# Keeping the layer 2 input weights resident, cutting the layer 3 recurrent weights during the first recurrence turn, and reassigning the first turn's residual work

A Trainium2 kernel in raw Bass, reviewed for correctness before it was run.

## The reference

~~~python
import numpy as np
import jax
import jax.numpy as jnp
def _softmax(x, axis=-1):
    return jax.nn.softmax(x, axis=axis)
def _gelu(x):
    return jax.nn.gelu(x, approximate=True)
def _silu(x):
    return jax.nn.silu(x)
def _sigmoid(x):
    return jax.nn.sigmoid(x)
def _layernorm(x, axis=-1, eps=1e-05):
    m = jnp.mean(x, axis=axis, keepdims=True)
    v = jnp.var(x, axis=axis, keepdims=True)
    return (x - m) / jnp.sqrt(v + eps)
def _scatter_add(tgt, idx, src, axis=0):
    return tgt.at[idx].add(src)
def _segment_sum(src, seg, n):
    return jax.ops.segment_sum(src, seg, n)
kernel_name = 'mk_cond_resid_d4_seqx_r2_74f21f'
def setup_inputs(seed: int=0):
    np.random.seed(seed)
    _w = jnp.asarray
    def _rec_inputs():
        import jax
        import jax.numpy as jnp
        _rk = jax.random.key(seed)
        x = -0.0002928 + 1 * jax.random.normal(jax.random.fold_in(_rk, 1), (2, 2048, 512), jnp.float32)
        _lenS = 2048 - jax.random.randint(jax.random.fold_in(_rk, 7), (2,), 0, max(1, 2048 // 4) + 1, jnp.int32)
        _lenS2 = 2048 - jax.random.randint(jax.random.fold_in(_rk, 8), (2,), 0, max(1, 2048 // 4) + 1, jnp.int32)
        cond_1024 = -0.00356592 + 0.997978 * jax.random.normal(jax.random.fold_in(_rk, 11), (2, 512), jnp.float32)
        return (x, cond_1024)
    x, cond_1024 = _rec_inputs()
    def _L0_cond_setup():
        import jax, jax.numpy as jnp
        import numpy as np
        B, T, D = (128, 32, 512)
        ADA, INTER, RANK = (512, 512, 8)
        LN_EPS = 1e-05
        def _layernorm(x, g, b):
            mu = jnp.mean(x, axis=-1, keepdims=True)
            var = jnp.var(x, axis=-1, keepdims=True)
            return (x - mu) * jax.lax.rsqrt(var + LN_EPS) * g + b
        key = jax.random.key(seed)
        ks = jax.random.split(key, 9)
        return {'x': jax.random.normal(ks[0], (B, T, D), dtype=jnp.float32), 'ada_emb': jax.random.normal(ks[1], (B, ADA), dtype=jnp.float32), 'base_layer': jax.random.normal(ks[2], (D, D), dtype=jnp.float32), 'w1': jax.random.normal(ks[3], (ADA, INTER), dtype=jnp.float32) * 0.02, 'b1': jnp.zeros((INTER,), dtype=jnp.float32), 'w2': jax.random.normal(ks[4], (INTER, 2 * D * RANK), dtype=jnp.float32) * 0.02, 'b2': jnp.zeros((2 * D * RANK,), dtype=jnp.float32), 'ln_g': jnp.ones((ADA,), dtype=jnp.float32), 'ln_b': jnp.zeros((ADA,), dtype=jnp.float32)}
    _L0_cond_all = _L0_cond_setup()
    _L0_cond_in = {k: v for k, v in _L0_cond_all.items() if k in ('base_layer', 'w1', 'b1', 'w2', 'b2', 'ln_g', 'ln_b')}
    del _L0_cond_all
    def _L1_cond_setup():
        import jax, jax.numpy as jnp
        import numpy as np
        B, S, I, H = (16, 1024, 512, 512)
        key = jax.random.key(seed)
        ks = jax.random.split(key, 6)
        scale_ih = 1.0 / np.sqrt(I)
        scale_hh = 1.0 / np.sqrt(H)
        return {'x': jax.random.normal(ks[0], (B, S, I), dtype=jnp.float32), 'hx': jax.random.normal(ks[1], (B, H), dtype=jnp.float32), 'W_ih': jax.random.normal(ks[2], (H, I), dtype=jnp.float32) * scale_ih, 'W_hh': jax.random.normal(ks[3], (H, H), dtype=jnp.float32) * scale_hh, 'b_ih': jax.random.normal(ks[4], (H,), dtype=jnp.float32) * scale_ih, 'b_hh': jax.random.normal(ks[5], (H,), dtype=jnp.float32) * scale_hh}
    _L1_cond_all = _L1_cond_setup()
    _L1_cond_in = {k: v for k, v in _L1_cond_all.items() if k in ('W_ih', 'W_hh', 'b_ih', 'b_hh')}
    del _L1_cond_all
    def _L2_cond_setup():
        import jax, jax.numpy as jnp
        import numpy as np
        D = 512
        H = 512
        key = jax.random.key(seed)
        k1, k2, k3, k4 = jax.random.split(key, 4)
        x = jax.random.normal(k1, (32, 256, D), dtype=jnp.float32)
        h0 = jax.random.normal(k2, (32, H), dtype=jnp.float32)
        Wx = jax.random.normal(k3, (D, 4 * H), dtype=jnp.float32) / jnp.sqrt(float(D))
        Wh = jax.random.normal(k4, (H, 4 * H), dtype=jnp.float32) / jnp.sqrt(float(H))
        b = jnp.zeros((4 * H,), dtype=jnp.float32)
        return {'x': x, 'h0': h0, 'Wx': Wx, 'Wh': Wh, 'b': b}
    _L2_cond_all = _L2_cond_setup()
    _L2_cond_in = {k: v for k, v in _L2_cond_all.items() if k in ('Wx', 'Wh', 'b')}
    del _L2_cond_all
    def _L3_cond_setup():
        import jax, jax.numpy as jnp
        import numpy as np
        import math
        D = 512
        H = 512
        key = jax.random.key(seed)
        k1, k2, k3, k4 = jax.random.split(key, 4)
        x = jax.random.normal(k1, (64, 256, D), dtype=jnp.float32)
        h0 = jax.random.normal(k2, (64, H), dtype=jnp.float32)
        Wx = jax.random.normal(k3, (D, 4 * H), dtype=jnp.float32) / math.sqrt(D)
        Wh = jax.random.normal(k4, (H, 4 * H), dtype=jnp.float32) / math.sqrt(H)
        b = jnp.zeros((4 * H,), dtype=jnp.float32)
        return {'x': x, 'h0': h0, 'Wx': Wx, 'Wh': Wh, 'b': b}
    _L3_cond_all = _L3_cond_setup()
    _L3_cond_in = {k: v for k, v in _L3_cond_all.items() if k in ('Wx', 'Wh', 'b')}
    del _L3_cond_all
    return {'x': x, 'cond_1024': cond_1024, 'L0_cond_base_layer': _L0_cond_in['base_layer'], 'L0_cond_w1': _L0_cond_in['w1'], 'L0_cond_b1': _L0_cond_in['b1'], 'L0_cond_w2': _L0_cond_in['w2'], 'L0_cond_b2': _L0_cond_in['b2'], 'L0_cond_ln_g': _L0_cond_in['ln_g'], 'L0_cond_ln_b': _L0_cond_in['ln_b'], 'L1_cond_W_ih': _L1_cond_in['W_ih'], 'L1_cond_W_hh': _L1_cond_in['W_hh'], 'L1_cond_b_ih': _L1_cond_in['b_ih'], 'L1_cond_b_hh': _L1_cond_in['b_hh'], 'L2_cond_Wx': _L2_cond_in['Wx'], 'L2_cond_Wh': _L2_cond_in['Wh'], 'L2_cond_b': _L2_cond_in['b'], 'L3_cond_Wx': _L3_cond_in['Wx'], 'L3_cond_Wh': _L3_cond_in['Wh'], 'L3_cond_b': _L3_cond_in['b']}
def reference(x, cond_1024, L0_cond_base_layer, L0_cond_w1, L0_cond_b1, L0_cond_w2, L0_cond_b2, L0_cond_ln_g, L0_cond_ln_b, L1_cond_W_ih, L1_cond_W_hh, L1_cond_b_ih, L1_cond_b_hh, L2_cond_Wx, L2_cond_Wh, L2_cond_b, L3_cond_Wx, L3_cond_Wh, L3_cond_b):
    import jax
    import jax.numpy as jnp
    def _L0_cond_ref(x, ada_emb, base_layer, w1, b1, w2, b2, ln_g, ln_b):
        import jax, jax.numpy as jnp
        import numpy as np
        B, T, D = (128, 32, 512)
        ADA, INTER, RANK = (512, 512, 8)
        LN_EPS = 1e-05
        def _layernorm(x, g, b):
            mu = jnp.mean(x, axis=-1, keepdims=True)
            var = jnp.var(x, axis=-1, keepdims=True)
            return (x - mu) * jax.lax.rsqrt(var + LN_EPS) * g + b
        b, t, d = x.shape
        ae = _layernorm(ada_emb, ln_g, ln_b)
        h = jax.nn.gelu(ae @ w1 + b1, approximate=False)
        xw = h @ w2 + b2
        x_a, x_b = jnp.split(xw, 2, axis=-1)
        x_a = x_a.reshape(b, d, RANK)
        x_b = x_b.reshape(b, d, RANK)
        layer = base_layer[None, :, :] + jnp.einsum('bdr,bkr->bdk', x_a, x_b)
        out = jnp.einsum('btc,bco->bto', x, layer)
        return x + out
    def _L1_cond_ref(x, hx, W_ih, W_hh, b_ih, b_hh):
        import jax, jax.numpy as jnp
        import numpy as np
        B, S, I, H = (16, 1024, 512, 512)
        h_term = hx @ W_hh.T + b_hh + b_ih
        x_term = jnp.einsum('bsi,hi->bsh', x, W_ih)
        out = jnp.tanh(x_term + h_term[:, None, :])
        return out
    def _L2_cond_ref(x, h0, Wx, Wh, b):
        import jax, jax.numpy as jnp
        import numpy as np
        D = 512
        H = 512
        Hdim = h0.shape[1]
        x_proj = jnp.einsum('ntd,df->ntf', x, Wx) + b
        def step(carry, xp_t):
            prev_h, prev_c = carry
            h_bar = xp_t + prev_h @ Wh
            i = jax.nn.sigmoid(h_bar[:, 0:Hdim])
            f = jax.nn.sigmoid(h_bar[:, Hdim:2 * Hdim])
            o = jax.nn.sigmoid(h_bar[:, 2 * Hdim:3 * Hdim])
            g = jnp.tanh(h_bar[:, 3 * Hdim:4 * Hdim])
            next_c = f * prev_c + i * g
            next_h = o * jnp.tanh(next_c)
            return ((next_h, next_c), next_h)
        c0 = jnp.zeros_like(h0)
        xs = jnp.swapaxes(x_proj, 0, 1)
        _, hs = jax.lax.scan(step, (h0, c0), xs)
        return jnp.swapaxes(hs, 0, 1)
    def _L3_cond_ref(x, h0, Wx, Wh, b):
        import jax, jax.numpy as jnp
        import numpy as np
        import math
        D = 512
        H = 512
        Hdim = h0.shape[1]
        xW = jnp.einsum('ntd,dk->ntk', x, Wx) + b
        c0 = jnp.zeros_like(h0)
        def step(carry, xw_t):
            prev_h, prev_c = carry
            a = xw_t + prev_h @ Wh
            i = jax.nn.sigmoid(a[:, :Hdim])
            f = jax.nn.sigmoid(a[:, Hdim:2 * Hdim])
            o = jax.nn.sigmoid(a[:, 2 * Hdim:3 * Hdim])
            g = jnp.tanh(a[:, 3 * Hdim:])
            next_c = f * prev_c + i * g
            next_h = o * jnp.tanh(next_c)
            return ((next_h, next_c), next_h)
        xW_t = jnp.swapaxes(xW, 0, 1)
        _, hs = jax.lax.scan(step, (h0, c0), xW_t)
        hn = jnp.swapaxes(hs, 0, 1)
        return hn
    x = x + _L0_cond_ref(x, cond_1024, L0_cond_base_layer, L0_cond_w1, L0_cond_b1, L0_cond_w2, L0_cond_b2, L0_cond_ln_g, L0_cond_ln_b)
    x = x + _L1_cond_ref(x, cond_1024, L1_cond_W_ih, L1_cond_W_hh, L1_cond_b_ih, L1_cond_b_hh)
    x = x + _L2_cond_ref(x, cond_1024, L2_cond_Wx, L2_cond_Wh, L2_cond_b)
    x = x + _L3_cond_ref(x, cond_1024, L3_cond_Wx, L3_cond_Wh, L3_cond_b)
    return x
_drawn_inputs = setup_inputs
def setup_inputs(seed=0):
    import zlib
    import numpy as np
    out = dict(_drawn_inputs(seed))
    spreads = {'L0_cond_b1': (0.0, 0.452),
     'L0_cond_b2': (0.0, 0.1),
     'L0_cond_ln_g': (1.0, 0.6),
     'L0_cond_ln_b': (0.0, 0.8),
     'L2_cond_b': (0.0, 2.0),
     'L3_cond_b': (0.0, 2.0)}
    factors = {'L1_cond_W_hh': 23.226,
     'L1_cond_b_ih': 64.0,
     'L1_cond_b_hh': 64.0,
     'L2_cond_Wx': 9.331,
     'L2_cond_Wh': 64.0,
     'L3_cond_Wx': 9.471,
     'L3_cond_Wh': 64.0}
    for name, (base, spread) in spreads.items():
        noise = np.random.default_rng([zlib.crc32(name.encode()), seed]).standard_normal(out[name].shape)
        drawn = base * np.exp(spread * noise) if base else spread * noise
        out[name] = jnp.asarray(drawn.astype(out[name].dtype))
    for name, factor in factors.items():
        out[name] = (out[name] * factor).astype(out[name].dtype)
    return out
~~~

## The kernel before

This version passed the check below.

Parts that the change does not touch are left out, as marked.

~~~python
from contextlib import ExitStack
import concourse.bass as bass
from concourse import mybir
F32 = mybir.dt.float32
BF16 = mybir.dt.bfloat16
ALU = mybir.AluOpType
ACT = mybir.ActivationFunctionType
AXX = mybir.AxisListType.X
P = 128
NB = 2
T = 2048
D = 512
NJ = 4
NH = 4
C = 32
RANK = 8
NG = 4
NM = NG * NH
EPS = 1e-5
PARTS = 3
ROWS = PARTS * NB
HB = NH * NB
GB = NM * NB
DMA = 16
TILE = 256
NTILE = T // TILE
TCOL = NB * TILE
HALF = NTILE // 2
CH = 64
NCH = T // CH
CCOL = NB * CH
QB = 512 // CCOL
NQ = NM // QB
assert QB == NH
LATE = HALF * TILE // CH
KEEP_WARM = 12
def block_cols(ap, h):
    return ap[:, P * h:P * h + P]
def upper(ap):
    names = " ".join("abcd"[:len(ap.shape) - 2])
    last = f"p {names} (n two) -> p {names} n two"
    return ap.bitcast(BF16).rearrange(last, two=2)[(slice(None),) * len(ap.shape) + (1,)]
class Memory:
    def __init__(self, nc, ctx):
        self.nc, self.ctx = nc, ctx
    def sb(self, name, shape, dt=F32):
        return self.ctx.enter_context(self.nc.sbuf_tensor(name, shape, dt))
    def ps(self, name):
        return self.ctx.enter_context(self.nc.psum_tensor(name, [P, 512], F32))
    def sem(self, name):
        return self.ctx.enter_context(self.nc.semaphore(name))
def load_blocked(eng, dst, src, sem):
    eng.dma_start(dst, src.rearrange("(h q) n -> q h n", q=P)).then_inc(sem, DMA)
def load_bias(eng, dst, src, sem):
    v = src.rearrange("(m q o) -> q m o", q=P, o=1)
    eng.dma_start(dst.rearrange("p (m o) -> p m o", o=1), v, allow_slow_non_contiguous=True).then_inc(sem, DMA)
def condition(nc, ins, keep, xw_dram):
    ident, cond_t, layer, wih_t, hterm = keep["ident"], keep["cond_t"], keep["layer"], keep["wih_t"], keep["hterm"]
    W2N = 1024
    NPIECE = 2 * D * RANK // W2N
    NW2 = 3
    with ExitStack() as ctx:
# ... lines 63 to 99 left out
        J_COND, J_AE, J_HID, J_TR, J_TERM, J_XW = 1, 2, 3, 4, 12, 13
        J_LAYER = J_XW + 2 * NPIECE
        V = {}
        with nc.Block() as block:
            @block.vector
            def _(dve):
                count = [0]
                def done(step, label=None):
                    step.then_inc(s_dve, 1)
                    count[0] += 1
                    if label:
                        V[label] = count[0]
                def chained(step, label=None):
                    done(step, label)
                    dve.wait_ge(s_dve, count[0])
# ... lines 115 to 156 left out
            def _(sp):
                sp.dma_start(cond[:, :], ins["cond"]).then_inc(s_ln, DMA)
                for dst, src in ((ln_g, ins["ln_g"]), (ln_b, ins["ln_b"])):
                    for b in range(NB):
                        sp.dma_start(dst[b:b + 1, :], src.rearrange("(o d) -> o d", o=1)).then_inc(s_ln, DMA)
                load_blocked(sp, w1[:, :, :], ins["w1"], s_w1)
                load_bias(sp, b1_t[:, :], ins["b1"], s_w1)
# ... lines 164 to 178 left out
            @block.gpsimd
            def _(pool):
                pool.memset(ident[:, :], 0.0).then_inc(s_pool, 1)
                pool.memset(hid_t[:, :, :], 0.0).then_inc(s_pool, 1)
                pool.wait_ge(s_pool, 2)
                pool.affine_select(out=ident[:, :], in_=ident[:, :], compare_op=ALU.not_equal, fill=1.0,
                                   base=0, pattern=[[-1, P]], channel_multiplier=1).then_inc(s_pool, 1)
# ... lines 186 to 253 left out
def front(nc, ins, keep, x1_dram, xp_dram, first, project, pool_stream=None):
    ident, layer, wih_t, hterm, bias = keep["ident"], keep["layer"], keep["wih_t"], keep["hterm"], keep["bias"][0]
    TR = TILE // P
    with ExitStack() as ctx:
        m = Memory(nc, ctx)
        rows = [m.sb(f"rows{i}_{first}", [P, NB, TR, D]) for i in range(2)]
        x_t = m.sb(f"x_t_{first}", [P, NH, TCOL])
        sum_t = m.sb(f"sum_t_{first}", [P, NH, TCOL])
        x0_t = m.sb(f"x0_t_{first}", [P, NH, TCOL])
        tanh_t = m.sb(f"tanh_t_{first}", [P, NH, TCOL])
        x1_t = m.sb(f"x1_t_{first}", [P, NH, NB, TILE])
        if project:
            wx = m.sb("wx2", [P, NH, NG * D])
            xp = m.sb("xp_stage", [P, TILE, GB])
        NBANK = 4
        bank = [m.ps(f"pbank{i}_{first}") for i in range(NBANK)]
        s_wx = m.sem(f"p_wx_{first}")
        s_rows = [m.sem(f"p_rows{i}_{first}") for i in range(2)]
        s_x1st = m.sem(f"p_x1st_{first}")
        s_xpst = m.sem(f"p_xpst_{first}")
        s_pe = m.sem(f"p_pe_{first}")
        s_act = m.sem(f"p_act_{first}")
        s_dve = m.sem(f"p_dve_{first}")
        J_T, J_L0, J_L1, J_XP = 0, NH, 2 * NH, 3 * NH
        JOBS = 3 * NH + (NM if project else 0)
        STEPS = 3 * NH + (NM // 2 if project else 0)
        assert JOBS % NBANK == 0
        def evacuated(k):
            if k < J_L0:
                return s_act, k + 1
            if k < J_L1:
                return s_dve, 2 * (k - J_L0) + 1
            if k < J_XP:
                return s_act, NH + 2 * (k - J_L1) + 2
            mblk = k - J_XP
            return (s_act if mblk % 2 else s_dve), 3 * NH + mblk // 2 + 1
        def at(u, per_tile, n):
            return u * per_tile + (per_tile + n)
        with nc.Block() as block:
            @block.sync
            def _(sp):
                def load_rows(u):
                    for b in range(NB):
                        src = ins["x"][b, bass.ds((first + u) * TILE, TILE), :].rearrange("(r p) d -> p r d", p=P)
                        sp.dma_start(rows[u % 2][:, b, :, :], src).then_inc(s_rows[u % 2], DMA)
                load_rows(0)
                if project:
                    load_blocked(sp, wx[:, :, :], ins["Wx2"], s_wx)
                for u in range(1, HALF):
                    if u >= 2:
                        sp.wait_ge(s_pe, at(u - 2, JOBS, J_L0))
                    load_rows(u)
                sp.wait_ge(s_x1st, (HALF + 1) * DMA)
                if project:
                    sp.wait_ge(s_xpst, (HALF + 1) * DMA)
            if pool_stream:
                block.gpsimd(pool_stream)
            @block.tensor
            def _(pe):
                pe.sem_inc(s_pe, JOBS)
                with pe.Fori(0, HALF // 2) as v:
                    for k in range(2):
                        u = 2 * v + k
                        def bank_of(job):
                            s, n = evacuated((job - NBANK) % JOBS)
                            pe.wait_ge(s, at(u, STEPS, n - (STEPS if job < NBANK else 0)))
                            return bank[job % NBANK]
                        pe.wait_ge(s_rows[k], v * (NB * DMA) + NB * DMA)
                        for h in range(NH):
# ... lines 323 to 326 left out
                            mm.then_inc(s_pe, 1)
                        pe.wait_ge(s_act, at(u, STEPS, NH))
                        for ho in range(NH):
                            to = bank_of(J_L0 + ho)
# ... lines 331 to 335 left out
                            mm.then_inc(s_pe, 1)
                        pe.wait_ge(s_dve, at(u, STEPS, 2 * NH))
                        for ho in range(NH):
                            to = bank_of(J_L1 + ho)
# ... lines 340 to 343 left out
                        if project:
                            pe.wait_ge(s_dve, at(u, STEPS, 3 * NH))
                            pe.wait_ge(s_wx, DMA)
                            for mblk in range(NM):
# ... lines 348 to 357 left out
            def _(act):
# ... lines 359 to 361 left out
                with act.Fori(0, HALF // 2) as v:
                    for k in range(2):
# ... lines 364 to 373 left out
                        if project:
                            act.wait_ge(s_xpst, u * DMA + DMA)
                            for mblk in range(1, NM, 2):
                                act.wait_ge(s_pe, at(u, JOBS, J_XP + mblk + 1))
                                act.activation(xp_block(mblk),
                                               bank[(J_XP + mblk) % NBANK][:, :].rearrange("p (b t) -> p b t", b=NB),
                                               ACT.Identity, bias=bias[:, mblk:mblk + 1]).then_inc(s_act, 1)
                        act.wait_ge(s_dve, at(u, STEPS, STEPS))
                        act.wait_ge(s_act, at(u, STEPS, STEPS))
                        act.dma_start(x1_dram[:, :, :, bass.ds((first + u) * TILE, TILE)], x1_t[:, :, :, :]).then_inc(s_x1st, DMA)
                        if project:
                            act.dma_start(xp_dram[:, bass.ds((first + u) * TILE, TILE), :], xp[:, :, :]).then_inc(s_xpst, DMA)
            @block.vector
            def _(dve):
                dve.sem_inc(s_dve, STEPS)
                with dve.Fori(0, HALF // 2) as v:
                    for k in range(2):
                        u = 2 * v + k
                        for h in range(NH):
                            dve.wait_ge(s_pe, at(u, JOBS, J_L0 + h + 1))
                            dve.tensor_tensor(sum_t[:, h, :], bank[(J_L0 + h) % NBANK][:, :], x_t[:, h, :],
                                              ALU.add).then_inc(s_dve, 1)
                            dve.wait_ge(s_dve, at(u, STEPS, 2 * h + 1))
                            dve.tensor_tensor(x0_t[:, h, :], sum_t[:, h, :], x_t[:, h, :], ALU.add).then_inc(s_dve, 1)
                        dve.wait_ge(s_x1st, u * DMA + DMA)
                        for h in range(NH):
                            dve.wait_ge(s_act, at(u, STEPS, NH + 2 * h + 2))
                            dve.tensor_tensor(x1_t[:, h, :, :], x0_t[:, h, :].rearrange("p (b t) -> p b t", b=NB),
                                              tanh_t[:, h, :].rearrange("p (b t) -> p b t", b=NB),
                                              ALU.add).then_inc(s_dve, 1)
                        if project:
                            dve.wait_ge(s_xpst, u * DMA + DMA)
                            for mblk in range(0, NM, 2):
                                dve.wait_ge(s_pe, at(u, JOBS, J_XP + mblk + 1))
                                dve.tensor_scalar(xp_block(mblk),
                                                  bank[(J_XP + mblk) % NBANK][:, :].rearrange("p (b t) -> p b t", b=NB),
                                                  bias[:, mblk:mblk + 1], None, ALU.add).then_inc(s_dve, 1)
def cut_weights(nc, ins, keep, ctx):
    m = Memory(nc, ctx)
    raw = [m.sb(f"raw{i}", [P, NG * D]) for i in range(2)]
    rest = m.sb("rest", [P, NG * D])
    s_raw = [m.sem(f"w_raw{i}") for i in range(2)]
    s_cut = m.sem("w_cut")
    STEPS = 4
    pieces = [(l, h) for l in range(2) for h in range(NH)]
    def by_tile(ap):
        return ap.rearrange("p (m j c) -> p j m c", m=NM, j=NJ)
    def stream(pool):
        def load(k):
            l, h = pieces[k]
            pool.dma_start(raw[k % 2][:, :], ins["Wh"][l][P * h:P * h + P, :]).then_inc(s_raw[k % 2], DMA)
        load(0)
        for k, (l, h) in enumerate(pieces):
            w, to = raw[k % 2], keep["wh"][l]
            if k:
                pool.wait_ge(s_cut, STEPS * k)
            if k + 1 < len(pieces):
                load(k + 1)
            pool.wait_ge(s_raw[k % 2], (k // 2 + 1) * DMA)
            pool.tensor_tensor(rest[:, :], w[:, :], upper(w[:, :]), ALU.subtract).then_inc(s_cut, 1)
            pool.tensor_copy(to[:, h, 0], by_tile(upper(w[:, :]))).then_inc(s_cut, 1)
            pool.wait_ge(s_cut, STEPS * k + 1)
            pool.tensor_copy(to[:, h, 1], by_tile(upper(rest[:, :]))).then_inc(s_cut, 1)
            pool.tensor_tensor(to[:, h, 2], by_tile(rest[:, :]), by_tile(upper(rest[:, :])),
                               ALU.subtract).then_inc(s_cut, 1)
    return stream
def recurrence(nc, ins, keep, x1_dram, xp_dram, out):
    ident, cond_t, (bias2, bias3) = keep["ident"], keep["cond_t"], keep["bias"]
    L2, L3 = 0, 1
    with ExitStack() as ctx:
        m = Memory(nc, ctx)
        wh = keep["wh"]
        wx = [m.sb(f"wxr{l}", [P, NH, NG * D]) for l in (L2, L3)]
        xp = keep["xp"]
        x1, x2, x2_before, y = (keep["chunks"][:, i] for i in range(4))
        y_rows = m.sb("y_rows", [CCOL, D])
        gates_t = [m.sb(f"gates_t{l}", [P, NM, NB + C]) for l in (L2, L3)]
        pre = [m.sb(f"pre{l}", [P, GB]) for l in (L2, L3)]
        sig = [m.sb(f"sig{l}", [P, 3 * HB]) for l in (L2, L3)]
        gc = [m.sb(f"gc{l}", [P, 2 * HB]) for l in (L2, L3)]
        prod = [m.sb(f"prod{l}", [P, 2 * HB]) for l in (L2, L3)]
        tanh_c = [m.sb(f"tanh_c{l}", [P, HB]) for l in (L2, L3)]
        state = [m.sb(f"state{l}", [P, NH, ROWS]) for l in (L2, L3)]
        gates = [m.ps(f"gates{l}") for l in (L2, L3)]
        bias_cols = m.sb("bias_cols", [P, NQ, QB * CCOL])
        bank = [m.ps(f"rbank{i}") for i in range(NQ)]
        rows = m.ps("rrows")
        unused = m.ps("runused")
        names = ("mm", "xp", "trans", "pre", "sig", "g", "prod", "c", "tanh", "h", "r1", "r2", "res")
        S = [{n: m.sem(f"r{l}_{n}") for n in names} for l in (L2, L3)]
        s_wx2 = [m.sem(f"r_wx2_{g}") for g in range(NG)]
        s_wx3 = m.sem("r_wx3")
        s_init = m.sem("r_init")
        s_bias = m.sem("r_bias")
        s_xp = m.sem("r_xp")
        s_q = m.sem("r_q")
        s_qd = m.sem("r_qd")
        s_keep = m.sem("r_keep")
        s_yt = m.sem("r_yt")
        s_yr = m.sem("r_yr")
        s_out = m.sem("r_out")
        s_lx1 = [m.sem(f"r_lx1_{i}") for i in range(2)]
        s_lmm = m.sem("r_lmm")
        s_lcopy = m.sem("r_lcopy")
        s_lstore = m.sem("r_lstore")
        late_x1 = (x2_before, y)
        stage = xp[L3]
        def part(st, k):
            return st[:, :, NB * k:NB * k + NB]
        def load_chunk(eng, c):
            eng.dma_start(xp[L2][:, :, :], xp_dram[:, bass.ds(c * CH, CH), :]).then_inc(s_xp, DMA)
            eng.dma_start(x1[:, :, :, :], x1_dram[:, :, :, bass.ds(c * CH, CH)]).then_inc(s_xp, DMA)
        with nc.Block() as block:
            @block.sync
            def _(sp):
                load_chunk(sp, 0)
                for g in range(NG):
                    cols = slice(D * g, D * g + D)
                    load_blocked(sp, wx[L2][:, :, cols], ins["Wx2"][:, cols], s_wx2[g])
                load_blocked(sp, wx[L3][:, :, :], ins["Wx3"], s_wx3)
            @block.vector
            def _(dve):
                for l in (L2, L3):
                    st = state[l]
                    before = 5 * l
                    dve.memset(gates[l][:, :], 0.0).then_inc(s_init, 1)
                    dve.memset(gc[l][:, :], 0.0).then_inc(s_init, 1)
                    dve.tensor_copy(part(st, 0), cond_t[:, :, :]).then_inc(s_init, 1)
                    dve.wait_ge(s_init, before + 3)
                    dve.tensor_tensor(part(st, 1), part(st, 0), upper(part(st, 0)), ALU.subtract).then_inc(s_init, 1)
                    dve.wait_ge(s_init, before + 4)
                    dve.tensor_tensor(part(st, 2), part(st, 1), upper(part(st, 1)), ALU.subtract).then_inc(s_init, 1)
            @block.gpsimd
            def _(pool):
                pool.memset(bias_cols[:, :, :], 0.0).then_inc(s_bias, 1)
                pool.wait_ge(s_bias, 1)
                for mblk in range(NM):
                    cols = bias_cols[:, mblk // QB, CCOL * (mblk % QB):CCOL * (mblk % QB) + CCOL]
                    pool.tensor_scalar(cols, cols, bias3[:, mblk:mblk + 1], None, ALU.add).then_inc(s_bias, 1)
        class Turn:
            def __init__(self, c, layers=(), project=True, rows=True):
                self.c, self.layers, self.project, self.rows = c, layers, project, rows
                self.first = isinstance(c, int) and c == 0
        def turns(eng, emit):
            emit(Turn(0, (L2,), project=False, rows=False))
            emit(Turn(1, (L2, L3), rows=False))
            with eng.Fori(2, NCH) as c:
                emit(Turn(c, (L2, L3)))
            emit(Turn(NCH, (L3,)))
            emit(Turn(NCH + 1, (), project=False))
        def rounds(eng, t, body, late=None, peel=False):
            if not t.layers:
                return
            if t.first:
                def two_chunks(v, last=False):
                    for k in range(2 * NQ):
                        i, r = divmod(k, NQ)
                        step = 2 * NQ * v + k
                        body(step + 1, step)
                        if late:
                            late(LATE + 2 * v + i, i, r, step + 1, last)
                loops = CH // (2 * NQ)
                assert LATE + 2 * loops == NCH
                with eng.Fori(0, loops - peel) as v:
                    two_chunks(v)
                if peel:
                    two_chunks(loops - 1, last=True)
                return
            with eng.Fori(0, CH) as step:
                body(t.c * CH + step + 1, step)
        with nc.Block() as block:
            @block.sync
            def _(sp):
                def turn(t):
                    if L2 in t.layers and not t.first:
                        sp.wait_ge(S[L2]["res"], t.c * CH + 1)
                        load_chunk(sp, t.c)
                    if t.first:
                        sp.wait_ge(s_lstore, (NCH - LATE) * DMA + DMA)
                    if t.rows:
                        sp.wait_ge(s_yr, t.c - 1)
                        for b in range(NB):
                            to = out[b, bass.ds((t.c - 2) * CH, CH), :]
                            sp.dma_start(to, y_rows[CH * b:CH * b + CH, :]).then_inc(s_out, DMA)
                sp.sem_inc(s_out, NB * DMA)
                turns(sp, turn)
                sp.wait_ge(s_out, (NCH + 1) * NB * DMA)
            @block.tensor
            def _(pe):
                def matmuls(l):
                    w = wh[l][:, :, :, :, :, :].rearrange("p h k j m c -> p h k j (m c)")
                    st = upper(state[l][:, :, :])
                    for h in range(NH):
                        for k in range(PARTS):
                            for j in range(NJ):
                                mm = pe.matmul(gates[l][C * j:C * j + ROWS, :], st[:, h, :], w[:, h, k, j, :],
                                               start=(h == 0 and k == 0), stop=(h == NH - 1 and k == PARTS - 1),
                                               tile_position=(0, C * j), skip_group_check=True)
                    return mm
                def turn(t):
                    if t.project:
                        pe.wait_ge(S[L2]["res"], t.c * CH + 1)
                        pe.wait_ge(s_wx3, DMA)
                        for k in range(NQ):
                            if k == NQ - 1 and t.rows:
                                pe.wait_ge(S[L3]["res"], t.c * CH + 1)
                            for mblk in range(QB * k, QB * k + QB):
                                to = bank[k][:, CCOL * (mblk % QB):CCOL * (mblk % QB) + CCOL]
                                for h in range(NH):
                                    mm = pe.matmul(to, wx[L3][:, h, P * mblk:P * mblk + P],
                                                   x2[:, h, :, :].rearrange("p b t -> p (b t)"),
                                                   start=(h == 0), stop=(h == NH - 1))
                            mm.then_inc(s_q, 1)
                    if t.rows:
                        if not t.project:
                            pe.wait_ge(S[L3]["res"], t.c * CH + 1)
                        for h in range(NH):
                            mm = pe.transpose(rows[0:CCOL, P * h:P * h + P], y[:, h, :, :].rearrange("p b t -> p (b t)"),
                                              ident[:, :])
                        mm.then_inc(s_yt, 1)
                    def one(n, step):
                        for l in t.layers:
                            pe.wait_ge(S[l]["r2"], n)
                            matmuls(l).then_inc(S[l]["mm"], 1)
                        if t.layers == (L3,):
                            for k in range(KEEP_WARM):
                                pe.matmul(unused[:, :], wh[L2][:, 0, 0, 0, 0:P // C, :].rearrange("p m c -> p (m c)"),
                                          wh[L2][:, 0, 0, 0, :, :].rearrange("p m c -> p (m c)"),
                                          start=True, stop=True)
                    def late(chunk, i, r, n, last):
                        if r == 0:
                            pe.wait_ge(s_lx1[i], (n - 1 - NQ * i) * (DMA // (2 * NQ)) + DMA)
                        pe.wait_ge(s_wx2[r], DMA)
                        pe.wait_ge(s_lcopy, n)
                        for mblk in range(QB * r, QB * r + QB):
                            to = bank[r][:, CCOL * (mblk % QB):CCOL * (mblk % QB) + CCOL]
                            for h in range(NH):
                                mm = pe.matmul(to, wx[L2][:, h, P * mblk:P * mblk + P],
                                               late_x1[i][:, h, :, :].rearrange("p b t -> p (b t)"),
                                               start=(h == 0), stop=(h == NH - 1))
                        mm.then_inc(s_lmm, 1)
                    rounds(pe, t, one, late)
                    if t.first:
                        pe.wait_ge(s_lcopy, CH + NQ)
                turns(pe, turn)
            @block.scalar
            def _(act):
                def turn(t):
                    if t.project:
                        act.wait_ge(s_qd, t.c * (NQ))
                    if L2 in t.layers:
                        act.wait_ge(s_xp, t.c * (2 * DMA) + 2 * DMA)
                    def one(n, step):
                        for l in t.layers:
                            act.copy(gates_t[l][:, :, 0:NB], xp[l][:, bass.ds(step, 1), :].rearrange(
                                "p o (m b) -> p (o m) b", b=NB)).then_inc(S[l]["xp"], 1)
                            act.wait_ge(S[l]["pre"], n)
                            act.activation(sig[l][:, :], pre[l][:, 0:3 * HB], ACT.Sigmoid).then_inc(S[l]["sig"], 1)
                            act.activation(gc[l][:, 0:HB], pre[l][:, 3 * HB:], ACT.Tanh).then_inc(S[l]["g"], 1)
                            act.wait_ge(S[l]["c"], n)
                            act.activation(tanh_c[l][:, :], gc[l][:, HB:], ACT.Tanh).then_inc(S[l]["tanh"], 1)
                    def load_x1(chunk, i):
                        src = x1_dram[:, :, :, bass.ds(chunk * CH, CH)]
                        act.dma_start(late_x1[i][:, :, :, :], src).then_inc(s_lx1[i], DMA)
                    def late(chunk, i, r, n, last):
                        act.wait_ge(s_lmm, n)
                        if r == 0:
                            act.wait_ge(s_lstore, (n - 1) * (DMA // NQ) + DMA)
                        for mblk in range(QB * r, QB * r + QB):
                            step = act.activation(stage[:, :, NB * mblk:NB * mblk + NB].rearrange("p t b -> p b t"),
                                                  bank[r][:, CCOL * (mblk % QB):CCOL * (mblk % QB) + CCOL].rearrange(
                                                      "p (b t) -> p b t", b=NB),
                                                  ACT.Identity, bias=bias2[:, mblk:mblk + 1])
                        step.then_inc(s_lcopy, 1)
                        if r == NQ - 1:
                            if not last:
                                load_x1(chunk + 2, i)
                            act.wait_ge(s_lcopy, n + NQ)
                            act.dma_start(xp_dram[:, bass.ds(chunk * CH, CH), :], stage[:, :, :]).then_inc(s_lstore, DMA)
                    if t.first:
                        for i in range(2):
                            load_x1(LATE + i, i)
                        act.sem_inc(s_lcopy, NQ)
                        act.sem_inc(s_lstore, DMA)
                    rounds(act, t, one, late, peel=True)
                act.sem_inc(S[L3]["sig"], CH)
                act.sem_inc(S[L3]["g"], CH)
                act.sem_inc(S[L3]["tanh"], CH)
                turns(act, turn)
            @block.gpsimd
            def _(pool):
                def turn(t):
                    def one(n, step):
                        for l in t.layers:
                            src, dst = ((x1, x2), (x2_before, y))[l]
                            pool.wait_ge(S[l]["h"], n)
                            pool.tensor_tensor(
                                dst[:, :, :, bass.ds(step, 1)], src[:, :, :, bass.ds(step, 1)],
                                part(state[l], 0).rearrange("p h (b o) -> p h b o", o=1),
                                ALU.add).then_inc(S[l]["res"], 1)
                    rounds(pool, t, one)
                pool.sem_inc(S[L2]["res"], 1)
                pool.sem_inc(S[L3]["res"], CH + 1)
                turns(pool, turn)
            @block.vector
            def _(dve):
                def turn(t):
                    if t.project:
                        for k in range(NQ):
                            dve.wait_ge(s_q, (t.c - 1) * (NQ) + (k + 1))
                            dve.tensor_tensor(xp[L3][:, :, GB // NQ * k:GB // NQ * k + GB // NQ].rearrange("p t n -> p n t"),
                                              bank[k][:, :].rearrange("p (n t) -> p n t", t=CH),
                                              bias_cols[:, k, :].rearrange("p (n t) -> p n t", t=CH),
                                              ALU.add).then_inc(s_qd, 1)
                    if t.rows:
                        dve.wait_ge(s_yt, t.c - 1)
                        dve.wait_ge(s_out, (t.c - 1) * (NB * DMA))
                        dve.tensor_copy(y_rows[:, :], rows[0:CCOL, :]).then_inc(s_yr, 1)
                    if t.project:
                        dve.wait_ge(S[L2]["res"], t.c * CH + 1)
                        dve.tensor_copy(x2_before[:, :, :, :], x2[:, :, :, :]).then_inc(s_keep, 1)
                    def one(n, step):
                        for l in t.layers:
                            s = S[l]
                            st = state[l]
                            dve.wait_ge(s["mm"], n)
                            dve.transpose(gates_t[l][:, :, NB:], gates[l][:, :].rearrange("p (m c) -> p m c", c=C)
# ... lines 701 to 703 left out
                            dve.tensor_reduce(pre[l][:, :].rearrange("p (m b) -> p m b", b=NB),
                                              gates_t[l][:, :, 0:NB + ROWS].rearrange(
                                                  "p m (k b) -> p m b k", b=NB)[:, :, :, ::-1],
                                              AXX, ALU.add).then_inc(s["pre"], 1)
                            dve.wait_ge(s["sig"], n)
                            dve.wait_ge(s["g"], n)
# ... lines 710 to 712 left out
                            dve.tensor_tensor(gc[l][:, HB:], prod[l][:, 0:HB], prod[l][:, HB:],
                                              ALU.add).then_inc(s["c"], 1)
                            dve.wait_ge(s["res"], n)
                            dve.wait_ge(s["tanh"], n)
                            dve.tensor_tensor(part(st, 0), sig[l][:, 2 * HB:].rearrange("p (h b) -> p h b", h=NH),
                                              tanh_c[l][:, :].rearrange("p (h b) -> p h b", h=NH),
                                              ALU.mult).then_inc(s["h"], 1)
                            dve.wait_ge(s["h"], n)
                            dve.tensor_tensor(part(st, 1), part(st, 0), upper(part(st, 0)),
                                              ALU.subtract).then_inc(s["r1"], 1)
                            dve.wait_ge(s["r1"], n)
                            dve.tensor_tensor(part(st, 2), part(st, 1), upper(part(st, 1)),
                                              ALU.subtract).then_inc(s["r2"], 1)
                    rounds(dve, t, one)
                    if t.first:
                        dve.wait_ge(s_lstore, (NCH - LATE) * DMA + DMA)
                for name in ("xp", "trans", "pre", "prod", "c", "h", "r1"):
                    dve.sem_inc(S[L3][name], CH)
                dve.sem_inc(S[L3]["mm"], CH)
                dve.sem_inc(S[L2]["r2"], 1)
                dve.sem_inc(S[L3]["r2"], CH + 1)
                turns(dve, turn)
def build(nc, ins, out):
    x1_dram = nc.dram_tensor("x1_t_all", [P, NH, NB, T], F32, kind="Internal").ap()
    xp_dram = nc.dram_tensor("xp2_all", [P, T, GB], F32, kind="Internal").ap()
    xw_dram = nc.dram_tensor("xw_ranks", [NB, RANK, 2 * D], F32, kind="Internal").ap()
    with ExitStack() as ctx:
        m = Memory(nc, ctx)
        keep = {
            "ident": m.sb("ident", [P, P]),
            "cond_t": m.sb("cond_t", [P, NH, NB]),
            "hterm": m.sb("hterm", [P, NH, NB]),
            "bias": [m.sb("bias2", [P, NM]), m.sb("bias3", [P, NM])],
        }
        area = [m.sb(f"area{i}", [P, NH * D])[:, :] for i in range(3)]
        keep["layer"] = [area[b].rearrange("p (h d) -> p h d", h=NH) for b in range(NB)]
        keep["wih_t"] = area[2].rearrange("p (h d) -> p h d", h=NH)
        keep["xp"] = [area[i].rearrange("p (t n) -> p t n", n=GB) for i in range(2)]
        keep["chunks"] = area[2].rearrange("p (k h b t) -> p k h b t", h=NH, b=NB, t=CH)
        condition(nc, ins, keep, xw_dram)
        front(nc, ins, keep, x1_dram, xp_dram, 0, project=True)
        keep["wh"] = [m.sb(f"wh{l}", [P, NH, PARTS, NJ, NM, C], BF16) for l in range(2)]
        with ExitStack() as inner:
            front(nc, ins, keep, x1_dram, xp_dram, HALF, project=False, pool_stream=cut_weights(nc, ins, keep, inner))
        recurrence(nc, ins, keep, x1_dram, xp_dram, out)
NAMES = {
    "x": "x", "cond": "cond_1024", "base": "L0_cond_base_layer", "w1": "L0_cond_w1", "b1": "L0_cond_b1",
    "w2": "L0_cond_w2", "b2": "L0_cond_b2", "ln_g": "L0_cond_ln_g", "ln_b": "L0_cond_ln_b",
    "W_ih": "L1_cond_W_ih", "W_hh": "L1_cond_W_hh", "b_ih": "L1_cond_b_ih", "b_hh": "L1_cond_b_hh",
    "Wx2": "L2_cond_Wx", "Wh2": "L2_cond_Wh", "b_l2": "L2_cond_b",
    "Wx3": "L3_cond_Wx", "Wh3": "L3_cond_Wh", "b_l3": "L3_cond_b",
}
def kernel(**inputs):
    import numpy as np
    import concourse.bacc as bacc
    from concourse.bass_utils import run_bass_kernel_spmd
    nc = bacc.Bacc("TRN2", target_bir_lowering=False, num_devices=1)
    arrays, ins = {}, {}
    for short, name in NAMES.items():
        a = np.ascontiguousarray(inputs[name])
        arrays[f"in_{short}"] = a
        ins[short] = nc.dram_tensor(f"in_{short}", a.shape, mybir.dt.from_np(a.dtype), kind="ExternalInput").ap()
    ins["Wh"] = [ins["Wh2"], ins["Wh3"]]
    out = nc.dram_tensor("out", (NB, T, D), F32, kind="ExternalOutput").ap()
    build(nc, ins, out)
    result = run_bass_kernel_spmd(nc, [arrays], core_ids=[0])
    return result.results[0]["out"]
~~~

## The change

The change loads `Wx2` once, in the first front pass, and keeps it in SBUF for the recurrence, so the second load goes away. Only `Wh2` is now cut into its three bf16 parts beside the second front pass. `Wh3` is cut on GpSimd during the first recurrence turn, when only layer 2 runs, using three quarters of the `wx3` tensor as scratch before `Wx3` is loaded there. The Vector engine takes over layer 2's residual add for that turn, and the first two late `x1` chunks are fetched one block earlier from the sync queue.

~~~diff
--- before.py
+++ after.py
@@ -261,10 +261,10 @@
         sum_t = m.sb(f"sum_t_{first}", [P, NH, TCOL])
         x0_t = m.sb(f"x0_t_{first}", [P, NH, TCOL])
         tanh_t = m.sb(f"tanh_t_{first}", [P, NH, TCOL])
         x1_t = m.sb(f"x1_t_{first}", [P, NH, NB, TILE])
+        wx = keep["wx2"]
         if project:
-            wx = m.sb("wx2", [P, NH, NG * D])
             xp = m.sb("xp_stage", [P, TILE, GB])
         NBANK = 4
         bank = [m.ps(f"pbank{i}_{first}") for i in range(NBANK)]
         s_wx = m.sem(f"p_wx_{first}")
@@ -407,44 +407,42 @@
                                 dve.wait_ge(s_pe, at(u, JOBS, J_XP + mblk + 1))
                                 dve.tensor_scalar(xp_block(mblk),
                                                   bank[(J_XP + mblk) % NBANK][:, :].rearrange("p (b t) -> p b t", b=NB),
                                                   bias[:, mblk:mblk + 1], None, ALU.add).then_inc(s_dve, 1)
-def cut_weights(nc, ins, keep, ctx):
-    m = Memory(nc, ctx)
-    raw = [m.sb(f"raw{i}", [P, NG * D]) for i in range(2)]
-    rest = m.sb("rest", [P, NG * D])
-    s_raw = [m.sem(f"w_raw{i}") for i in range(2)]
-    s_cut = m.sem("w_cut")
+def recurrent_weights(m, name):
+    return m.sb(name, [P, NH, PARTS, NJ, NM, C], BF16)
+def cut_weights(m, source, parts, buffers, name):
+    *raw, rest = buffers
+    s_raw = [m.sem(f"{name}_raw{i}") for i in range(2)]
+    s_cut = m.sem(f"{name}_cut")
     STEPS = 4
-    pieces = [(l, h) for l in range(2) for h in range(NH)]
     def by_tile(ap):
         return ap.rearrange("p (m j c) -> p j m c", m=NM, j=NJ)
     def stream(pool):
-        def load(k):
-            l, h = pieces[k]
-            pool.dma_start(raw[k % 2][:, :], ins["Wh"][l][P * h:P * h + P, :]).then_inc(s_raw[k % 2], DMA)
+        def load(h):
+            pool.dma_start(raw[h % 2], source[P * h:P * h + P, :]).then_inc(s_raw[h % 2], DMA)
         load(0)
-        for k, (l, h) in enumerate(pieces):
-            w, to = raw[k % 2], keep["wh"][l]
-            if k:
-                pool.wait_ge(s_cut, STEPS * k)
-            if k + 1 < len(pieces):
-                load(k + 1)
-            pool.wait_ge(s_raw[k % 2], (k // 2 + 1) * DMA)
-            pool.tensor_tensor(rest[:, :], w[:, :], upper(w[:, :]), ALU.subtract).then_inc(s_cut, 1)
-            pool.tensor_copy(to[:, h, 0], by_tile(upper(w[:, :]))).then_inc(s_cut, 1)
-            pool.wait_ge(s_cut, STEPS * k + 1)
-            pool.tensor_copy(to[:, h, 1], by_tile(upper(rest[:, :]))).then_inc(s_cut, 1)
-            pool.tensor_tensor(to[:, h, 2], by_tile(rest[:, :]), by_tile(upper(rest[:, :])),
-                               ALU.subtract).then_inc(s_cut, 1)
-    return stream
+        for h in range(NH):
+            w = raw[h % 2]
+            if h:
+                pool.wait_ge(s_cut, STEPS * h)
+            if h + 1 < NH:
+                load(h + 1)
+            pool.wait_ge(s_raw[h % 2], (h // 2 + 1) * DMA)
+            pool.tensor_tensor(rest, w, upper(w), ALU.subtract).then_inc(s_cut, 1)
+            pool.tensor_copy(parts[:, h, 0], by_tile(upper(w))).then_inc(s_cut, 1)
+            pool.wait_ge(s_cut, STEPS * h + 1)
+            pool.tensor_copy(parts[:, h, 1], by_tile(upper(rest))).then_inc(s_cut, 1)
+            pool.tensor_tensor(parts[:, h, 2], by_tile(rest), by_tile(upper(rest)), ALU.subtract).then_inc(s_cut, 1)
+    return stream, (s_cut, STEPS * NH)
 def recurrence(nc, ins, keep, x1_dram, xp_dram, out):
     ident, cond_t, (bias2, bias3) = keep["ident"], keep["cond_t"], keep["bias"]
     L2, L3 = 0, 1
     with ExitStack() as ctx:
         m = Memory(nc, ctx)
-        wh = keep["wh"]
-        wx = [m.sb(f"wxr{l}", [P, NH, NG * D]) for l in (L2, L3)]
+        wh = [keep["wh2"], recurrent_weights(m, "wh3")]
+        wx = [keep["wx2"], m.sb("wx3", [P, NH, NG * D])]
+        cut3, wh3_cut = cut_weights(m, ins["Wh3"], wh[L3], [wx[L3][:, i, :] for i in range(3)], "wh3")
         xp = keep["xp"]
         x1, x2, x2_before, y = (keep["chunks"][:, i] for i in range(4))
         y_rows = m.sb("y_rows", [CCOL, D])
         gates_t = [m.sb(f"gates_t{l}", [P, NM, NB + C]) for l in (L2, L3)]
@@ -460,9 +458,8 @@
         rows = m.ps("rrows")
         unused = m.ps("runused")
         names = ("mm", "xp", "trans", "pre", "sig", "g", "prod", "c", "tanh", "h", "r1", "r2", "res")
         S = [{n: m.sem(f"r{l}_{n}") for n in names} for l in (L2, L3)]
-        s_wx2 = [m.sem(f"r_wx2_{g}") for g in range(NG)]
         s_wx3 = m.sem("r_wx3")
         s_init = m.sem("r_init")
         s_bias = m.sem("r_bias")
         s_xp = m.sem("r_xp")
@@ -482,16 +479,16 @@
             return st[:, :, NB * k:NB * k + NB]
         def load_chunk(eng, c):
             eng.dma_start(xp[L2][:, :, :], xp_dram[:, bass.ds(c * CH, CH), :]).then_inc(s_xp, DMA)
             eng.dma_start(x1[:, :, :, :], x1_dram[:, :, :, bass.ds(c * CH, CH)]).then_inc(s_xp, DMA)
+        def load_late_x1(eng, chunk, i):
+            eng.dma_start(late_x1[i], x1_dram[:, :, :, bass.ds(chunk * CH, CH)]).then_inc(s_lx1[i], DMA)
         with nc.Block() as block:
             @block.sync
             def _(sp):
                 load_chunk(sp, 0)
-                for g in range(NG):
-                    cols = slice(D * g, D * g + D)
-                    load_blocked(sp, wx[L2][:, :, cols], ins["Wx2"][:, cols], s_wx2[g])
-                load_blocked(sp, wx[L3][:, :, :], ins["Wx3"], s_wx3)
+                for i in range(2):
+                    load_late_x1(sp, LATE + i, i)
             @block.vector
             def _(dve):
                 for l in (L2, L3):
                     st = state[l]
@@ -509,8 +506,13 @@
                 pool.wait_ge(s_bias, 1)
                 for mblk in range(NM):
                     cols = bias_cols[:, mblk // QB, CCOL * (mblk % QB):CCOL * (mblk % QB) + CCOL]
                     pool.tensor_scalar(cols, cols, bias3[:, mblk:mblk + 1], None, ALU.add).then_inc(s_bias, 1)
+        def residual(eng, l, step):
+            src, dst = ((x1, x2), (x2_before, y))[l]
+            eng.tensor_tensor(dst[:, :, :, bass.ds(step, 1)], src[:, :, :, bass.ds(step, 1)],
+                              part(state[l], 0).rearrange("p h (b o) -> p h b o", o=1),
+                              ALU.add).then_inc(S[l]["res"], 1)
         class Turn:
             def __init__(self, c, layers=(), project=True, rows=True):
                 self.c, self.layers, self.project, self.rows = c, layers, project, rows
                 self.first = isinstance(c, int) and c == 0
@@ -548,8 +550,10 @@
                     if L2 in t.layers and not t.first:
                         sp.wait_ge(S[L2]["res"], t.c * CH + 1)
                         load_chunk(sp, t.c)
                     if t.first:
+                        sp.wait_ge(*wh3_cut)
+                        load_blocked(sp, wx[L3][:, :, :], ins["Wx3"], s_wx3)
                         sp.wait_ge(s_lstore, (NCH - LATE) * DMA + DMA)
                     if t.rows:
                         sp.wait_ge(s_yr, t.c - 1)
                         for b in range(NB):
@@ -602,9 +606,8 @@
                                           start=True, stop=True)
                     def late(chunk, i, r, n, last):
                         if r == 0:
                             pe.wait_ge(s_lx1[i], (n - 1 - NQ * i) * (DMA // (2 * NQ)) + DMA)
-                        pe.wait_ge(s_wx2[r], DMA)
                         pe.wait_ge(s_lcopy, n)
                         for mblk in range(QB * r, QB * r + QB):
                             to = bank[r][:, CCOL * (mblk % QB):CCOL * (mblk % QB) + CCOL]
                             for h in range(NH):
@@ -614,8 +617,9 @@
                         mm.then_inc(s_lmm, 1)
                     rounds(pe, t, one, late)
                     if t.first:
                         pe.wait_ge(s_lcopy, CH + NQ)
+                        pe.wait_ge(*wh3_cut)
                 turns(pe, turn)
             @block.scalar
             def _(act):
                 def turn(t):
@@ -631,11 +635,8 @@
                             act.activation(sig[l][:, :], pre[l][:, 0:3 * HB], ACT.Sigmoid).then_inc(S[l]["sig"], 1)
                             act.activation(gc[l][:, 0:HB], pre[l][:, 3 * HB:], ACT.Tanh).then_inc(S[l]["g"], 1)
                             act.wait_ge(S[l]["c"], n)
                             act.activation(tanh_c[l][:, :], gc[l][:, HB:], ACT.Tanh).then_inc(S[l]["tanh"], 1)
-                    def load_x1(chunk, i):
-                        src = x1_dram[:, :, :, bass.ds(chunk * CH, CH)]
-                        act.dma_start(late_x1[i][:, :, :, :], src).then_inc(s_lx1[i], DMA)
                     def late(chunk, i, r, n, last):
                         act.wait_ge(s_lmm, n)
                         if r == 0:
                             act.wait_ge(s_lstore, (n - 1) * (DMA // NQ) + DMA)
@@ -646,14 +647,12 @@
                                                   ACT.Identity, bias=bias2[:, mblk:mblk + 1])
                         step.then_inc(s_lcopy, 1)
                         if r == NQ - 1:
                             if not last:
-                                load_x1(chunk + 2, i)
+                                load_late_x1(act, chunk + 2, i)
                             act.wait_ge(s_lcopy, n + NQ)
                             act.dma_start(xp_dram[:, bass.ds(chunk * CH, CH), :], stage[:, :, :]).then_inc(s_lstore, DMA)
                     if t.first:
-                        for i in range(2):
-                            load_x1(LATE + i, i)
                         act.sem_inc(s_lcopy, NQ)
                         act.sem_inc(s_lstore, DMA)
                     rounds(act, t, one, late, peel=True)
                 act.sem_inc(S[L3]["sig"], CH)
@@ -662,16 +661,15 @@
                 turns(act, turn)
             @block.gpsimd
             def _(pool):
                 def turn(t):
+                    if t.first:
+                        cut3(pool)
+                        return
                     def one(n, step):
                         for l in t.layers:
-                            src, dst = ((x1, x2), (x2_before, y))[l]
                             pool.wait_ge(S[l]["h"], n)
-                            pool.tensor_tensor(
-                                dst[:, :, :, bass.ds(step, 1)], src[:, :, :, bass.ds(step, 1)],
-                                part(state[l], 0).rearrange("p h (b o) -> p h b o", o=1),
-                                ALU.add).then_inc(S[l]["res"], 1)
+                            residual(pool, l, step)
                     rounds(pool, t, one)
                 pool.sem_inc(S[L2]["res"], 1)
                 pool.sem_inc(S[L3]["res"], CH + 1)
                 turns(pool, turn)
@@ -722,8 +720,10 @@
                                               ALU.subtract).then_inc(s["r1"], 1)
                             dve.wait_ge(s["r1"], n)
                             dve.tensor_tensor(part(st, 2), part(st, 1), upper(part(st, 1)),
                                               ALU.subtract).then_inc(s["r2"], 1)
+                            if t.first:
+                                residual(dve, l, step)
                     rounds(dve, t, one)
                     if t.first:
                         dve.wait_ge(s_lstore, (NCH - LATE) * DMA + DMA)
                 for name in ("xp", "trans", "pre", "prod", "c", "h", "r1"):
@@ -749,12 +749,16 @@
         keep["wih_t"] = area[2].rearrange("p (h d) -> p h d", h=NH)
         keep["xp"] = [area[i].rearrange("p (t n) -> p t n", n=GB) for i in range(2)]
         keep["chunks"] = area[2].rearrange("p (k h b t) -> p k h b t", h=NH, b=NB, t=CH)
         condition(nc, ins, keep, xw_dram)
+        keep["wx2"] = m.sb("wx2", [P, NH, NG * D])
         front(nc, ins, keep, x1_dram, xp_dram, 0, project=True)
-        keep["wh"] = [m.sb(f"wh{l}", [P, NH, PARTS, NJ, NM, C], BF16) for l in range(2)]
+        keep["wh2"] = recurrent_weights(m, "wh2")
         with ExitStack() as inner:
-            front(nc, ins, keep, x1_dram, xp_dram, HALF, project=False, pool_stream=cut_weights(nc, ins, keep, inner))
+            n = Memory(nc, inner)
+            buffers = [n.sb(f"raw{i}", [P, NG * D])[:, :] for i in range(3)]
+            cut, _ = cut_weights(n, ins["Wh2"], keep["wh2"], buffers, "wh2")
+            front(nc, ins, keep, x1_dram, xp_dram, HALF, project=False, pool_stream=cut)
         recurrence(nc, ins, keep, x1_dram, xp_dram, out)
 NAMES = {
     "x": "x", "cond": "cond_1024", "base": "L0_cond_base_layer", "w1": "L0_cond_w1", "b1": "L0_cond_b1",
     "w2": "L0_cond_w2", "b2": "L0_cond_b2", "ln_g": "L0_cond_ln_g", "ln_b": "L0_cond_ln_b",
@@ -771,9 +775,8 @@
     for short, name in NAMES.items():
         a = np.ascontiguousarray(inputs[name])
         arrays[f"in_{short}"] = a
         ins[short] = nc.dram_tensor(f"in_{short}", a.shape, mybir.dt.from_np(a.dtype), kind="ExternalInput").ap()
-    ins["Wh"] = [ins["Wh2"], ins["Wh3"]]
     out = nc.dram_tensor("out", (NB, T, D), F32, kind="ExternalOutput").ap()
     build(nc, ins, out)
     result = run_bass_kernel_spmd(nc, [arrays], core_ids=[0])
     return result.results[0]["out"]
~~~

## The check

The check is the build for the chip, then a run in the instruction-level simulator with its race detector on. The run must end, and the outputs must be finite and agree with the reference within bounds. The ways it can end:

A. it passes
B. a data race: two accesses to the same memory (SBUF, PSUM or DRAM) that nothing orders, a PSUM bank conflict among them
C. a semaphore race: a wait that different increments can meet, or an increment or clear that is not ordered with a wait and can change what the wait sees
D. deadlock or hang: instructions wait on each other for ever, whether the build finds the cycle, the simulator stops, or the run times out
E. NaN or inf turns up in an output or on the way
F. wrong values: finite, but they differ from the reference by more than the check allows
G. a read of memory that was never written or still holds another tile's data, or an access out of bounds
H. the build refuses the kernel: no space, an operand or instruction that the hardware rules do not allow, or a check of the builder such as low-precision accumulation
I. the chip stops the program with an error

## The review, before the run

**`wx3` as scratch, then as weights (most new ordering).** GpSimd loads `Wh3` rows into `wx3[:, 0]` and `wx3[:, 1]`, and keeps `rest` in `wx3[:, 2]`.
- Each trip makes four increments of `s_cut`, so four trips give 16, which equals `STEPS * NH`.
- Reloading `raw[0]` at h=1 follows `wait_ge(s_cut, 4)`. Reloading `raw[1]` at h=2 follows 8.
- The data waits on `s_raw` are 16, 16, 32, 32, matching two loads per buffer.
- `rest` is rewritten only after `STEPS * h`, when both of its readers have finished.
- The sync engine runs `sp.wait_ge(*wh3_cut)` before `load_blocked(... ins["Wx3"], s_wx3)`. At 16 every read and write of the scratch has completed.
- The projection still waits for `s_wx3`.

**`wh3` into the matmuls.** Layer 3 first runs in turn 1. PE passes `pe.wait_ge(*wh3_cut)` at the end of turn 0, after its late work. The keep-warm matmuls read `wh[L2]` only.

**`wh2` and `wx2`.** `wh2` is complete at the end of the second front's block. `bias_cols` and the last state remainder already rely on such a block end in the passing version. `wx2` is written once, and PE waits for `s_wx` in the first front. The second front never touches it, so dropping `s_wx2` loses no ordering.

**`S[L2]["res"]`, now raised by two engines (deserves the least trust).**
- GpSimd adds 1 before its turns, so nothing in the cut delays it.
- Vector at n=1 needs 1, which only that increment can give. Its own increments follow that wait.
- At step n the count is 1 + (n−1) = n, so the wait before rewriting `part(st, 0)` covers the previous residual's read.
- After 64 steps the count is 65 = `CH + 1`, which sync, PE and Vector wait for in turn 1.
- GpSimd's next increment needs `h` ≥ 65. Vector reaches that only after its own wait for 65 and after PE's projection.
- The sync load of chunk 1 also precedes that increment, because the step needs the new `xp`. No wait can be met by a wrong increment.

**Residual data on Vector.** The Trainium skill's "VectorE: DVE Perf Modes" says pipeline drain does not make a same-engine read after write safe.
- Here `dve.wait_ge(s["h"], n)` stands between the write of part 0 and its read.
- The load of `x1` is ordered through ScalarE's `s_xp` wait, then `s["xp"]`/`s["sig"]`, which Vector observes.
- `x2` is read in turn 1 only after 65.
- Sync overwrites `x1` only after 65.
- The operands start at partition 0 and have at most three free dimensions, the form GpSimd already ran.

**Late `x1` prefetch.** Sync issues the first DMA into each buffer, after having waited for all `x1` stores in the front. PE waits for 16v+16 on each `s_lx1[i]`. ScalarE refills only after `s_lmm` shows PE has read the buffer, so increments from the two queues are serial. Eight loads give 128, the last wait's value.

**Progress.** In turn 0, Vector, PE's late work and ScalarE need nothing from the cut, and the cut needs nothing from them. Sync waits for it in turn 0, where nothing waits for sync, and PE waits for it only afterwards. There is no cycle.

**Space.** The recurrence holds about 204,700 bytes per partition, the same set of sizes as before. The second front falls to about 189,000. Both are below the roughly 208 KiB usable figure in the Trainium skill's "SBUF — State Buffer". PSUM still uses eight banks.

**Views and numerics.** `upper` on a slice of `wx3` bitcasts an offset view, as it already does for `part(st, 1)`. The three-way split and the fp32 add are unchanged. All four rows of `wh3` and all 64 columns of `x2` are written before use.

Chances: A 0.89, B 0.03, C 0.03, D 0.01, E 0.005, F 0.01, G 0.005, H 0.015, I 0.005.

Forecast: A

## The result

The version passed the check.

## Why

The run shows one thing: this version built, ran to the end and agreed with the reference, with the race detector on. No earlier try of the change and no run with a part left out is shown. The explanation below comes from reading the code, and every slip described in it is not run.

**Scratch inside `wx3`.** GpSimd uses `wx3[:, 0]` to `wx3[:, 2]` as `raw` and `rest`. Sync later loads `Wx3` over them. Each of the four trips raises the cut semaphore four times, so `STEPS * NH` is 16, and 16 is reached only when every operation of the cut has completed. `sp.wait_ge(*wh3_cut)` stands before `load_blocked(... ins["Wx3"], s_wx3)`. Without that line the load could overwrite rows of `Wh3` still being cut, which is a data race. Inside the cut, `pool.wait_ge(s_cut, STEPS * h)` keeps each refill and each new `rest` behind the earlier readers.

**`wh3` into PE.** `pe.wait_ge(*wh3_cut)` ends PE's turn 0, and layer 3 first runs in turn 1. A second path also orders it. In turn 1 PE waits for `s_wx3` before its rounds, and sync issues that load only after its own wait for the cut. With the sync wait in place, PE's own wait is therefore a second guard.

**`S[L2]["res"]` with two incrementing engines.** GpSimd adds 1 at the start, and Vector then adds 1 per step of turn 0. At step n the wait asks for n, and the count is 1 + (n − 1). After 64 steps it is 65, the value that turn 1 asks for. GpSimd returns from turn 0 after `cut3(pool)`, so it adds nothing there. Its next increment needs `h` at 65. Vector raises that only after its own `dve.wait_ge(S[L2]["res"], t.c * CH + 1)` and after `s_q`, which needs PE's projection. Had GpSimd kept its rounds in turn 0 as well, each step would have counted twice, and waits could have been met too early.

**Residual on Vector.** `residual(dve, l, step)` reads `part(state[l], 0)` after `dve.wait_ge(s["h"], n)`, which follows the write. Placed between the write and that wait, the read would have no semaphore ordering it behind the write. The load of `x1` reaches Vector through ScalarE's `s_xp` wait and then `dve.wait_ge(s["sig"], n)`. The next write of part 0 waits for `res`.

**`wx2` kept.** PE waits for `s_wx` in the first front, and the tensor is allocated in `build`'s own memory before that front, so nothing reuses its bytes. Had it stayed inside `front`, its space could have gone to later tensors.

**Late `x1`.** Sync issues the first load into each buffer. ScalarE refills a buffer only after `act.wait_ge(s_lmm, n)`, by which time PE has waited for the earlier load. One first load and seven refills make 128, and PE's last wait is 16·7 + 16 = 128.

**Space.** The shapes add up to 204,672 bytes per partition in the recurrence, as before. In the second front they add up to 189,120, against 205,504 before.

The pass does not settle which waits could be removed, nor whether the change is faster.

## On a chip

A simulator pass leaves the speed on a chip open: during the first turn GpSimd's cut reads SBUF while Vector runs instructions with two SBUF inputs, and the Trainium skill's "SBUF — State Buffer" says these take an exclusive lock, so one side waits for the whole of the other's instruction. The semaphores order the accesses whichever side waits, which rests on the code. No run on a chip is shown.

## The review in hindsight

The forecast was right. The deciding step was the count on `S[L2]["res"]`: "At step n the count is 1 + (n−1) = n", followed by the check that GpSimd's next increment cannot come before every waiter on 65 has passed. That closed the most likely semaphore race, an increment moved from one engine to another in a single turn.

The treatment of `wx3` was also sound: it counted 16 increments and found both waits on that value.

One point is less sharp than it could be. For `wh3` the review names only `pe.wait_ge(*wh3_cut)`. The chain from `sp.wait_ge(*wh3_cut)` through `s_wx3` orders the same read, so the sync wait carries more weight than the review says. The verdict does not change.

## What to carry to other kernels

When work moves from one engine to another for part of a loop, recount the semaphore it raises across the boundary, and show that the new owner's last increment is observed before the old owner's next one. When a tensor serves as scratch before its real load, look for a wait on the full count of the scratch work in front of that load, on the queue that issues it. When a write and its reader come to sit on the same Vector queue, look for a semaphore wait between them, because queue order alone does not make the read safe.
